# A change to a kernel

A Trainium2 kernel in raw Bass. Each change is traced through the code before it is run; then its result is given, and at the end why.

## The inputs

From the reference program:

~~~python
kernel_name = 'mk_recurrent_d4_jaxref_r8_d4bd1c'
~~~

The reference program's inputs, by name, type and shape:

~~~text
L0_attn_x: float32 [8, 512, 128]
L0_attn_w_attn: float32 [384, 128]
L0_attn_w_proj: float32 [128, 128]
L0_ffn_gate_w: float32 [16, 128]
L0_ffn_expert_bias: float32 [16]
L0_ffn_w_gate: float32 [16, 128, 128]
L0_ffn_w_up: float32 [16, 128, 128]
L0_ffn_w_down: float32 [16, 128, 128]
L0_ffn_shared_gate_w: float32 [128, 128]
L0_ffn_shared_up_w: float32 [128, 128]
L0_ffn_shared_down_w: float32 [128, 128]
L1_attn_qkv_w: float32 [128, 384]
L1_attn_qkv_b: float32 [384]
L1_attn_out_w: float32 [128, 128]
L1_attn_out_b: float32 [128]
L1_ffn_Wg: float32 [8, 128]
L1_ffn_W1: float32 [8, 128, 512]
L1_ffn_W2: float32 [8, 512, 128]
L2_attn_Wq: float32 [128, 128]
L2_attn_Wk: float32 [128, 128]
L2_attn_Wv: float32 [128, 128]
L2_attn_Wo: float32 [128, 128]
L2_attn_bo: float32 [128]
L2_ffn_W_fc: float32 [512, 128]
L2_ffn_ln_w: float32 [512]
L2_ffn_ln_b: float32 [512]
L2_ffn_W_proj: float32 [128, 512]
L3_attn_Wq: float32 [128, 128]
L3_attn_bq: float32 [128]
L3_attn_Wk: float32 [128, 128]
L3_attn_bk: float32 [128]
L3_attn_Wv: float32 [128, 128]
L3_attn_bv: float32 [128]
L3_attn_Wo: float32 [128, 128]
L3_attn_bo: float32 [128]
L3_ffn_router_w: float32 [8, 128]
L3_ffn_w1: float32 [8, 512, 128]
L3_ffn_b1: float32 [8, 512]
L3_ffn_w2: float32 [8, 128, 512]
L3_ffn_b2: float32 [8, 128]
~~~

## The kernel

This version passes the check below. Parts that the changes do not touch are left out, as marked.

~~~python
from contextlib import ExitStack
import numpy as np
import concourse.bass as bass
from concourse import mybir
F32 = mybir.dt.float32
F32R = mybir.dt.float32r
BF16 = mybir.dt.bfloat16
ALU = mybir.AluOpType
ACT = mybir.ActivationFunctionType
AX = mybir.AxisListType
P = 128
D = 128
B, T = 8, 512
NB = T // P
H, HD = 16, 8
# ... lines 16 to 30 left out
        self.sem, self.per = sems.new(name), per
    def now(self, b, n):
        return (b + 1) * self.per + n
# ... lines 34 to 49 left out
        dve.tensor_scalar(m["xn"][:, i, :], block_of(m["x"], k, i), m["mean_var"][:, i, 0:1],
                          m["rstd"][:, i:i + 1], ALU.subtract, ALU.mult).then_inc(s["xn"].sem, 1)
def prep_gpsimd(pool, s, m, k):
    pool.wait_ge(s["mean_var"].sem, s["mean_var"].now(k, NB))
    pool.sem_inc(m["passed"], 1)
    pool.tensor_scalar(m["var_eps"][:, :], m["mean_var"][:, :, 1], LN_EPS, 1.0, ALU.add,
                       ALU.mult).then_inc(s["var_eps"].sem, 1)
    pool.wait_ge(s["var_eps"].sem, s["var_eps"].now(k, 1))
    pool.tensor_tensor(m["rstd"][:, :], m["var_eps"][:, :], m["minus_half"][:, :],
                       ALU.pow).then_inc(s["rstd"].sem, 1)
def prep_tensor(pe, s, m, k, bank):
    pe.wait_ge(s["xn"].sem, s["xn"].now(k, NB))
# ... lines 62 to 71 stand in the diff
                      ALU.subtract).then_inc(s["xnT_lo"].sem, 1)
PREP = dict(stats=NB, mean_var=NB, var_eps=1, rstd=1, xn=NB, xnT_ps=1, xnT=1, xnT_hi=1, xnT_lo=1)
def prep_tiles(m, sb):
    m["stats"] = sb("stats", [P, NB, 6], F32)
    m["mean_var"] = sb("mean_var", [P, NB, 2], F32)
    m["var_eps"] = sb("var_eps", [P, NB], F32)
    m["rstd"] = sb("rstd", [P, NB], F32)
    m["xn"] = sb("xn", [P, NB, D], F32)
    m["xnT"] = sb("xnT", [P, T], F32)
    m["xnT_hi"] = sb("xnT_hi", [P, T], F32R)
    m["xnT_lo"] = sb("xnT_lo", [P, T], F32R)
def product3(pe, out, w_hi, w_lo, m):
    pe.matmul(out, w_hi, m["xnT_hi"][:, :], start=True, stop=False)
    pe.matmul(out, w_lo, m["xnT_hi"][:, :], start=False, stop=False)
    return pe.matmul(out, w_hi, m["xnT_lo"][:, :], start=False, stop=True)
# ... lines 87 to 90 left out
E8, FC = 8, 4
# ... lines 92 to 97 left out
def softmax_layer(nc, layer, g, d):
    power_law = layer == 3
    with ExitStack() as ctx:
# ... lines 101 to 105 left out
        NPIECE = E8 * FC * P // 512
        wup_hi = sb("wup_hi", [P, E8 * FC * P], F32R)
        wup_lo = sb("wup_lo", [P, E8 * FC * P], F32R)
        wdn = sb("wdn", [P, E8, FC, D], F32)
        wqk_hi = sb("wqk_hi", [P, 2, 4, P], F32R)
        wqk_lo = sb("wqk_lo", [P, 2, 4, P], F32R)
        wv = sb("wv", [P, D], F32)
# ... lines 113 to 117 left out
        b1 = sb("b1", [P, E8, FC], F32)
# ... lines 119 to 150 left out
        NH = len(range(E8 * FC))
        s = signals(sems, layer, **PREP, qk_ps=8, qk_hi=8, qk_lo=8, qm=16, v_ps=1,
# ... lines 153 to 156 left out
                    up=NH, hid=NH, dn=NH, y_mul=E8, y=E8 - 1, gate=1, upd=1, updT=1, x_new=1)
# ... lines 158 to 164 left out
        w_down = sems.new(f"w_down_{layer}")
        block = ctx.enter_context(nc.Block())
        bank = g["bank"]
        QK_SPLITS = 4
        small = [(wv, d["wv"]), (wo, d["wo"]), (wr, d["wr"]), (bqk, d["bqk"]), (bv, d["bv"]),
# ... lines 170 to 173 left out
        N_SPLIT = QK_SPLITS + NPIECE
        N_PIECES = N_SPLIT + E8 * P // 512
        def piece(n):
            if n < QK_SPLITS:
# ... lines 178 to 180 left out
            if n < N_SPLIT:
                c = slice((n - QK_SPLITS) * 512, (n - QK_SPLITS + 1) * 512)
                return wup_hi[:, c], wup_lo[:, c], d["wup"][:, c]
            c = slice((n - N_SPLIT) * 512, (n - N_SPLIT + 1) * 512)
            return select[:, :, :].rearrange("k e p -> k (e p)")[:, c], None, d["select"][:, c]
        def staged(n):
            src = piece(n)[2]
            return stage[n % len(stage)][0:src.shape[0], 0:src.shape[1]]
        @block.sync
        def _(sync):
            for x in s.values():
                sync.sem_inc(x.sem, x.per)
            for tile, src in small:
                sync.dma_start(tile[:], src).then_inc(w_small, 16)
            for n in range(N_PIECES):
# ... lines 196 to 203 stand in the diff
            prep_gpsimd(pool, s, m, 0)
            fills = [(k4[96:P, :, :].bitcast(F32), 1.0), (qm[96:P, :, :].bitcast(F32), 0.0),
                     (neg_max[:, :, :], 0.0), (c_t[:, :].bitcast(F32), 0.0), (lg[:, :, :], -3e38),
                     (two[:, :, :], -3e38), (probs[:, :, 896:1024], 0.0),
                     (vs[:, :, :, :, :].bitcast(F32), 0.0)]
            for par in range(2):
                for j in range(4):
                    c = 64 * (1 - par) + 16 * j
                    fills.append((vs[:, par, :, j, c:c + 16].bitcast(F32), 1.0))
            pool.wait_ge(s["rstd"].sem, s["rstd"].now(0, 1))
            for n, (tile, value) in enumerate(fills):
                if n:
                    pool.wait_ge(setup, n)
                pool.memset(tile, value).then_inc(setup, 1)
            with pool.Fori(0, B) as b:
                def masked(h):
                    gr = h // 4
                    pool.wait_ge(s["qk_lo"].sem, s["qk_lo"].now(b, 2 * gr + 1))
# ... lines 222 to 241 left out
                for gr in range(4):
                    for h in range(4 * gr, 4 * gr + 4):
                        masked_max(h)
                    for h in range(4 * gr + 7, 4 * gr + 11):
                        if 8 <= h < H:
                            pool.wait_ge(s["qm_max"].sem, s["qm_max"].now(b, 4 * gr + 4))
                            masked(h)
                pool.wait_ge(s["qm_max"].sem, s["qm_max"].now(b, 16))
                prep_gpsimd(pool, s, m, b + 1)
                pool.wait_ge(s["gate"].sem, s["gate"].now(b, 1))
                pool.wait_ge(s["updT"].sem, s["updT"].before(b, 1))
                pool.tensor_tensor(upd[:, :], gate[:, :], s_t[:, :], ALU.mult)\
                    .then_inc(s["upd"].sem, 1)
# ... lines 255 to 261 stand in the diff
            act.wait_ge(w_small, N_SMALL)
            act.wait_ge(w_lo, N_SPLIT)
            act.wait_ge(setup, SETUP)
            with act.Fori(0, B) as b:
                act.preload_act_table_set(EXP_LN)
                for n in range(8):
                    a, gr = n % 2, n // 2
                    act.wait_ge(s["qk_ps"].sem, s["qk_ps"].now(b, n + 1))
                    if n == 0:
                        act.wait_ge(s["qm"].sem, s["qm"].before(b, 16))
                        act.wait_ge(s["s_ps"].sem, s["s_ps"].before(b, 48))
                    out = (k4 if a else q4)[0:96, gr, :]
                    act.activation(out, bank[3 + n % 4][0:96, :], ACT.Identity,
                                   bias=bqk[0:96, a, gr:gr + 1]).then_inc(s["qk_hi"].sem, 1)
                def router_exp():
                    act.wait_ge(s["route"].sem, s["route"].now(b, 12))
                    act.activation(lg_exp[:, :, :], lg_rel[:, :, :], ACT.Exp)\
                        .then_inc(s["lg_exp"].sem, 1)
                def max_to_sbuf(gr):
                    act.wait_ge(s["maxT"].sem, s["maxT"].now(b, gr + 1))
                    act.activation(q4[96:112, gr, :], bank[5][96:112, :], ACT.Copy)\
                        .then_inc(s["max_t"].sem, 1)
                def exps(h):
# ... lines 285 to 293 left out
                    for k, (lo, end) in enumerate(HALVES):
# ... lines 295 to 300 left out
                        act.activation(p_hi[:, h % 2, lo:end], probs[:, h % 2, lo:end], ACT.Copy)\
                            .then_inc(s["p_hi"].sem, 1)
                def denominator(gr):
                    rows = slice(64, 128) if gr % 2 == 0 else slice(0, 64)
                    act.wait_ge(s["pv"].sem, s["pv"].now(b, 4 * gr + 4))
                    if gr >= 2:
                        act.wait_ge(s["o_t"].sem, s["o_t"].now(b, gr - 1))
                    else:
                        act.wait_ge(s["o_t"].sem, s["o_t"].before(b, gr + 3))
                    act.activation(den_inv[rows, :], bank[6 + gr % 2][rows, :], ACT.Ln)\
                        .then_inc(s["den_ln"].sem, 1)
                    act.wait_ge(s["den_ln"].sem, s["den_ln"].now(b, gr + 1))
# ... lines 313 to 321 stand in the diff
                        denominator(h // 4 - 1)
                denominator(3)
                def hidden(n):
                    e, f = n // FC, n % FC
                    act.wait_ge(s["up"].sem, s["up"].now(b, n + 1))
                    if n >= 3:
                        act.wait_ge(s["dn"].sem, s["dn"].now(b, n - 2))
                    else:
                        act.wait_ge(s["dn"].sem, s["dn"].before(b, NH - 2 + n))
                    act.activation(hid[:, n % 3, :], bank[n % 3][:, :],
                                   ACT.Gelu if power_law else ACT.Silu,
                                   bias=b1[:, e, f:f + 1] if power_law else 0.0)\
                        .then_inc(s["hid"].sem, 1)
                hidden(0)
                hidden(1)
                act.wait_ge(s["s_ps_out"].sem, s["s_ps_out"].now(b, 1))
                act.wait_ge(s["upd"].sem, s["upd"].before(b, 1))
                act.activation(s_t[:, :], bank[6][:, :], ACT.Identity, bias=bo[:, 0:1])\
                    .then_inc(s["s_t"].sem, 1)
                act.wait_ge(s["cT_ps"].sem, s["cT_ps"].now(b, 1))
                act.wait_ge(s["c_ps"].sem, s["c_ps"].before(b, E8))
# ... lines 343 to 348 stand in the diff
                    if e:
                        act.wait_ge(s["y_mul"].sem, s["y_mul"].now(b, e))
# ... lines 351 to 357 stand in the diff
        def _(dve):
            prep_vector(dve, s, m, 0)
            prep_vector_lo(dve, s, m, 0, bank[7])
            dve.wait_ge(w_small, N_SMALL)
            dve.wait_ge(setup, SETUP)
            for n in range(N_SPLIT):
                dve.wait_ge(w_hi, n + 1)
                hi, lo, _ = piece(n)
                dve.tensor_tensor(lo, staged(n), hi.bitcast(F32), ALU.subtract).then_inc(w_lo, 1)
            dve.wait_ge(w_hi, N_PIECES)
            with dve.Fori(0, B) as b:
                def values():
                    dve.wait_ge(s["v_ps"].sem, s["v_ps"].now(b, 1))
                    dve.wait_ge(s["vs"].sem, s["vs"].before(b, 8))
                    dve.tensor_tensor(v_f[:, :, :],
                                      bank[7][:, :].rearrange("p (i e) -> p i e", i=NB),
                                      bv[:, :].unsqueeze(1).to_broadcast([P, NB, D]), ALU.add)\
                        .then_inc(s["v_f"].sem, 1)
                def group_values(gr):
                    dve.wait_ge(s["v_f"].sem, s["v_f"].now(b, 1))
                    if gr >= 2:
                        dve.wait_ge(s["pv"].sem, s["pv"].now(b, 4 * (gr - 1)))
                    else:
                        dve.wait_ge(s["pv"].sem, s["pv"].before(b, 4 * (gr + 3)))
                    par = gr % 2
                    v = v_f[:, :, 32 * gr:32 * gr + 32].rearrange("p i (j e) -> p i j e", j=4)
                    def part(at):
                        t0 = vs[:, par, 0, 0, 64 * par + at:64 * par + at + HD]
                        return bass.AP(tensor=t0.tensor, offset=t0.offset,
                                       ap=[t0.ap[0], [4 * P, NB], [P + 16, 4], [1, HD]])
                    dve.tensor_copy(part(0), v).then_inc(s["vs"].sem, 1)
                    dve.wait_ge(s["vs"].sem, s["vs"].now(b, 2 * gr + 1))
                    dve.tensor_tensor(part(HD), v, part(0).bitcast(F32), ALU.subtract)\
                        .then_inc(s["vs"].sem, 1)
                def route(n):
                    dve.wait_ge(s["route"].sem, s["route"].now(b, n))
                def route_top():
                    dve.wait_ge(s["lg_ps"].sem, s["lg_ps"].now(b, 1))
                    dve.tensor_copy(lg[:, :, 0:E8],
                                    bank[7][:, 0:NB * E8].rearrange("p (i e) -> p i e", i=NB))\
                        .then_inc(s["route"].sem, 1)
                    route(1)
                    dve.sem_inc(m["passed"], 1)
                    for i in range(NB):
                        dve.max(top[:, i, :], lg[:, i, :]).then_inc(s["route"].sem, 1)
                    route(5)
                    dve.tensor_copy(two[:, :, 0:2], top[:, :, 0:2]).then_inc(s["route"].sem, 1)
                    route(6)
                    dve.sem_inc(m["passed"], 1)
                    for i in range(NB):
                        dve.match_replace(rest[:, i, :], two[:, i, :], lg[:, i, :], 3e38)\
                            .then_inc(s["route"].sem, 1)
                    route(10)
                    dve.tensor_tensor(chosen[:, :, :], rest[:, :, 0:E8], lg[:, :, 0:E8],
                                      ALU.not_equal).then_inc(s["route"].sem, 1)
                    dve.tensor_tensor(lg_rel[:, :, :], lg[:, :, 0:E8],
                                      top[:, :, 0:1].to_broadcast([P, NB, E8]), ALU.subtract)\
                        .then_inc(s["route"].sem, 1)
                def route_rest():
                    dve.wait_ge(s["lg_exp"].sem, s["lg_exp"].now(b, 1))
                    dve.tensor_tensor(c_raw[:, :, :], lg_exp[:, :, :], chosen[:, :, :], ALU.mult)\
                        .then_inc(s["route"].sem, 1)
                    route(13)
                    dve.tensor_reduce(c_sum[:, :], c_raw[:, :, :], AX.X, ALU.add)\
                        .then_inc(s["route"].sem, 1)
                    route(14)
                    dve.reciprocal(c_inv[:, :], c_sum[:, :]).then_inc(s["route"].sem, 1)
                    route(15)
                    dve.wait_ge(s["cT_ps"].sem, s["cT_ps"].before(b, 1))
                    dve.tensor_tensor(c_tok[:, :, :], c_raw[:, :, :],
                                      c_inv[:, :].unsqueeze(2).to_broadcast([P, NB, E8]),
                                      ALU.mult).then_inc(s["route"].sem, 1)
                for n in range(8):
                    a, gr = n % 2, n // 2
                    rows = slice(64, 96) if a == 0 else slice(32, 64)
                    tile = (k4 if a else q4)[:, gr, :]
                    dve.wait_ge(s["qk_hi"].sem, s["qk_hi"].now(b, n + 1))
                    dve.scalar_tensor_tensor(out=tile[rows, :], in0=bank[3 + n % 4][rows, :],
                                             scalar=bqk[rows, a, gr:gr + 1],
                                             in1=tile[rows, :].bitcast(F32), op0=ALU.add,
# ... lines 438 to 446 stand in the diff
                            dve.wait_ge(s["maxT"].sem, s["maxT"].now(b, h // 4))
                        else:
                            dve.wait_ge(s["maxT"].sem, s["maxT"].before(b, 4))
                    for k, i in enumerate(reversed(range(NB))):
                        bk, lo, n = MAX_AT[i]
                        ready = 4 * h + (k + 1 if k < 2 else 4)
                        dve.wait_ge(s["max_ps"].sem, s["max_ps"].now(b, ready))
                        dve.tensor_reduce(neg_max[:, i, 96 + h:97 + h], bank[bk][:, lo:lo + n],
                                          AX.X, ALU.max, negate=True)\
                            .then_inc(s["neg_max"].sem, 1)
                def normalise(gr):
                    num = slice(64, 128) if gr % 2 else slice(0, 64)
                    den = slice(0, 64) if gr % 2 else slice(64, 128)
                    dve.wait_ge(s["den_inv"].sem, s["den_inv"].now(b, gr + 1))
                    if gr == 0:
                        dve.wait_ge(s["s_ps_out"].sem, s["s_ps_out"].before(b, 1))
                    dve.tensor_tensor(o_t[num, gr // 2, :], bank[6 + gr % 2][num, :],
                                      den_inv[den, :], ALU.mult).then_inc(s["o_t"].sem, 1)
                def lower(h):
                    for k, (lo, end) in enumerate(HALVES):
                        dve.wait_ge(s["p_hi"].sem, s["p_hi"].now(b, 2 * h + k + 1))
                        dve.tensor_tensor(p_lo[:, h % 2, lo:end], probs[:, h % 2, lo:end],
                                          p_hi[:, h % 2, lo:end].bitcast(F32), ALU.subtract)\
# ... lines 470 to 477 stand in the diff
                    if h % 4 == 2 and h > 4:
                        normalise(h // 4 - 1)
                        if h // 4 < 3:
                            group_values(h // 4 + 1)
                normalise(3)
                dve.wait_ge(s["c_hi"].sem, s["c_hi"].now(b, 1))
                dve.tensor_tensor(c_t[32:32 + E8, :], bank[7][0:E8, :],
# ... lines 485 to 490 stand in the diff
                        dve.wait_ge(s["gate"].sem, s["gate"].before(b, 1))
                    elif e > 1:
                        dve.wait_ge(s["y"].sem, s["y"].now(b, e - 1))
                    out = y_one[:, :] if e else acc[:, :]
                    if power_law:
                        dve.scalar_tensor_tensor(out=out, in0=bank[3 + e % 2][:, :],
                                                 scalar=b2[:, e:e + 1], in1=c_all[:, :],
                                                 op0=ALU.add, op1=ALU.mult)\
                            .then_inc(s["y_mul"].sem, 1)
                    else:
                        dve.tensor_tensor(out, bank[3 + e % 2][:, :], c_all[:, :], ALU.mult)\
                            .then_inc(s["y_mul"].sem, 1)
                    if e:
                        dve.wait_ge(s["y_mul"].sem, s["y_mul"].now(b, e + 1))
                        dve.tensor_tensor(acc[:, :], acc[:, :], y_one[:, :], ALU.add)\
# ... lines 506 to 512 stand in the diff
                                  ALU.add).then_inc(s["x_new"].sem, 1)
        @block.tensor
        def _(pe):
            prep_tensor(pe, s, m, 0, bank[7])
            pe.wait_ge(w_small, N_SMALL)
            pe.wait_ge(setup, SETUP)
            pe.wait_ge(w_lo, N_SPLIT)
            pe.wait_ge(w_hi, N_PIECES)
            def queries_keys(k, n):
                a, gr = n % 2, n // 2
                if n >= 4:
                    pe.wait_ge(s["qk_lo"].sem, s["qk_lo"].now(k, n - 3))
                elif n < 2:
                    pe.wait_ge(s["y_mul"].sem, s["y_mul"].before(k, E8 - 1 + n))
                elif n == 2:
# ... lines 528 to 532 left out
            def first_queries_keys(k):
                pe.wait_ge(s["xnT_hi"].sem, s["xnT_hi"].now(k, 1))
                pe.wait_ge(s["xnT_lo"].sem, s["xnT_lo"].now(k, 1))
                for n in range(3):
                    queries_keys(k, n)
            first_queries_keys(0)
            with pe.Fori(0, B) as b:
                pe.wait_ge(s["xnT"].sem, s["xnT"].now(b, 1))
                def per_block(w, n, signal):
                    for i in range(NB):
                        last = pe.matmul(bank[7][:, i * n:(i + 1) * n],
                                         m["xnT"][:, i * P:(i + 1) * P], w, start=True, stop=True)
                    last.then_inc(s[signal].sem, 1)
# ... lines 546 to 557 stand in the diff
                            pe.wait_ge(s["max_t"].sem, s["max_t"].now(b, h // 4))
                        pe.matmul(bank[bk][:, lo:lo + n], qm[0:96, h % 8, i * P:(i + 1) * P],
                                  k4[0:96, gr, 0:n], start=True, stop=False)
                        last = pe.matmul(bank[bk][:, lo + i * P:lo + (i + 1) * P],
                                         g["ident_bf"][:, :], g["causal_q"][:, :],
                                         start=False, stop=True)
                        last.then_inc(s["max_ps"].sem, 1)
                def transpose_max(gr):
                    pe.wait_ge(s["neg_max"].sem, s["neg_max"].now(b, 16 * gr + 16))
                    for i in range(NB):
                        last = pe.transpose(bank[5][0:112, i * P:(i + 1) * P], neg_max[:, i, :],
                                            g["ident"][:, :])
                    last.then_inc(s["maxT"].sem, 1)
                def scores(h):
                    gr = h // 4
                    pe.wait_ge(s["qm_max"].sem, s["qm_max"].now(b, h + 1))
                    for c, blocks in enumerate([(0,), (1,), (3, 2)]):
                        if h:
                            pe.wait_ge(s["probs"].sem, s["probs"].now(b, 3 * (h - 1) + c + 1))
                        else:
                            pe.wait_ge(s["hid"].sem, s["hid"].before(b, NH))
# ... lines 579 to 597 left out
                def times_values(h):
                    gr, par = h // 4, h // 4 % 2
                    if h % 4 == 0:
                        pe.wait_ge(s["vs"].sem, s["vs"].now(b, 2 * gr + 2))
                        if gr == 0:
                            pe.wait_ge(s["qk_lo"].sem, s["qk_lo"].now(b, 8))
                        elif gr == 1:
                            pe.wait_ge(s["route"].sem, s["route"].now(b, 1))
                        else:
                            pe.wait_ge(s["o_t"].sem, s["o_t"].now(b, gr - 1))
                    for k, (kb, q0, at) in enumerate(PV_AT):
                        n = T - q0
                        pe.wait_ge(s["p_lo"].sem, s["p_lo"].now(b, 2 * h + 1 + k // 2))
                        pe.matmul(bank[6 + par][:, q0:T], vs[:, par, kb, h % 4, :],
                                  p_hi[:, h % 2, at:at + n], start=h % 4 == 0 and k == 0,
                                  stop=False)
                        last = pe.matmul(bank[6 + par][:, q0:T], vs[:, par, kb, h % 4, :],
# ... lines 615 to 630 stand in the diff
                        max_scores(h + AHEAD_MAX)
                    if h:
# ... lines 633 to 639 stand in the diff
                    else:
                        pe.wait_ge(s["probs"].sem, s["probs"].now(b, 48))
                    c = slice(n * P, (n + 1) * P)
# ... lines 643 to 649 stand in the diff
                pe.matmul(bank[6][:, :], wo[:, 1, :], o_t[:, 1, :], start=False, stop=True)\
                    .then_inc(s["s_ps_out"].sem, 1)
                pe.wait_ge(s["route"].sem, s["route"].now(b, 16))
                for i in range(NB):
                    last = pe.transpose(bank[7][0:E8, i * P:(i + 1) * P], c_tok[:, i, :],
                                        g["ident"][:, :])
                last.then_inc(s["cT_ps"].sem, 1)
                def down(n):
                    e, f = n // FC, n % FC
                    pe.wait_ge(s["hid"].sem, s["hid"].now(b, n + 1))
                    if n == 0:
                        pe.wait_ge(w_down, 16)
                    if f == 0 and e >= 2:
                        pe.wait_ge(s["y_mul"].sem, s["y_mul"].now(b, e - 1))
                    elif n == 0:
                        pe.wait_ge(s["neg_max"].sem, s["neg_max"].now(b, 64))
                    pe.matmul(bank[3 + e % 2][:, :], wdn[:, e, f, :], hid[:, n % 3, :],
                              start=(f == 0), stop=(f == FC - 1)).then_inc(s["dn"].sem, 1)
                def spread(e):
                    if e:
                        pe.wait_ge(s["c_all"].sem, s["c_all"].now(b, e))
                    else:
                        pe.wait_ge(s["c_lo"].sem, s["c_lo"].now(b, 1))
                        pe.wait_ge(s["max_t"].sem, s["max_t"].now(b, 4))
                    pe.matmul(bank[5][:, :], select[:, e, :], c_t[:, :], start=True, stop=True)\
                        .then_inc(s["c_ps"].sem, 1)
# ... lines 676 to 682 stand in the diff
                    if n == 20:
                        prep_tensor(pe, s, m, b + 1, bank[7])
                down(NH - 2)
                down(NH - 1)
                first_queries_keys(b + 1)
                pe.wait_ge(s["upd"].sem, s["upd"].now(b, 1))
                for i in range(NB):
                    last = pe.transpose(bank[6][:, i * P:(i + 1) * P], upd[:, i * P:(i + 1) * P],
                                        g["ident"][:, :])
                last.then_inc(s["updT"].sem, 1)
E16 = 16
ROUTE_SCALE = 2.826
# ... lines 695 to 699 left out
def linear_tiles(m, sb):
    m["e_qk"] = sb("e_qk", [P, 2, 2 * D], F32)
    m["phi"] = sb("phi", [P, 2, 2 * D], F32)
    m["v_one"] = sb("v_one", [P, 2, H, HW], F32)
    m["u"] = sb("u", [P, NB, H * UW], F32)
    m["u_sum"] = sb("u_sum", [P, 2, H * UW], F32)
    m["w"] = sb("w", [P, H * UW], F32)
    m["num"] = sb("num", [P, H, HW], F32)
    m["den"] = sb("den", [P, H], F32)
    m["den_inv"] = sb("den_inv", [P, H], F32)
# ... lines 710 to 716 left out
def linear_scalar(act, s, m, b, i, bank):
# ... lines 718 to 725 left out
    act.activation(m["v_one"][:, i % 2, :, 0:HD],
                   qkv[:, 2 * D:3 * D].rearrange("p (h e) -> p h e", h=H), ACT.Copy)\
# ... lines 728 to 742 left out
def linear_vector_phi(dve, s, m, b, i, bank):
# ... lines 744 to 756 left out
    phi_k = phi[:, D:2 * D].rearrange("p (h d) -> p h d", h=H)
    shape = [P, H, HD, HW]
    dve.tensor_tensor(m["u"][:, i, :].rearrange("p (h d e) -> p h d e", h=H, d=HD),
# ... lines 760 to 762 left out
def linear_vector_out(dve, s, m, b, i, psum, eps):
# ... lines 764 to 774 left out
    dve.tensor_reduce(m["num"][:, :, :],
                      m["w"][:, :].rearrange("p (h d e) -> p h e d", h=H, d=HD), AX.X, ALU.add)\
# ... lines 777 to 785 left out
    dve.tensor_tensor(m["o"][:, i, :].rearrange("p (h e) -> p h e", h=H), m["num"][:, :, 0:HD],
                      m["den_inv"][:, :].unsqueeze(2).to_broadcast([P, H, HD]), ALU.mult)\
        .then_inc(s["o"].sem, 1)
def linear_tensor_qkv(pe, s, m, b, i, bank):
    if i >= 2:
        pe.wait_ge(s["phi"].sem, s["phi"].now(b, i - 1))
    pe.matmul(bank[4 + i % 2][:, 0:3 * D], m["xnT"][:, i * P:(i + 1) * P], m["wqkv"][:, :],
# ... lines 793 to 807 left out
def linear_layer(nc, layer, g, d):
    moe = layer == 0
    with ExitStack() as ctx:
# ... lines 811 to 816 left out
        bank, psum = g["bank"], g["psum"]
        names = dict(PREP, **LIN)
        small = [(m["wqkv"], d["wqkv"]), (m["wo"], d["wo"])]
        if moe:
            NE = E16 + 1
            wup_hi = sb("wup_hi", [P, NE, 2, P], F32R)
            wup_lo = sb("wup_lo", [P, NE, 2, P], F32R)
            wdn = sb("wdn", [P, NE, D], F32)
# ... lines 825 to 847 left out
            names.update(lg_ps=1, lg_exp=1, route=16, cT_ps=1, c_hi=1, c_lo=1, up=NE, silu=NE,
# ... lines 849 to 853 left out
        else:
# ... lines 855 to 878 left out
            names.update(up=4, hid=4, mean_ps=1, cen=4, sq=4, var_ps=1, var_eps_t=1, rstd_t=1,
# ... lines 880 to 889 left out
        w_down = sems.new(f"w_down_{layer}")
# ... lines 891 to 893 left out
        def _(sync):
# ... lines 895 to 898 left out
            if moe:
                for n in range(N_PIECES):
# ... lines 901 to 904 left out
                    if n == 0:
                        sync.dma_start(wdn[:], d["wdn"]).then_inc(w_down, 16)
# ... lines 907 to 928 left out
                prep_gpsimd(pool, s, m, b + 1)
                if not moe:
                    pool.wait_ge(s["var_eps_t"].sem, s["var_eps_t"].now(b, 1))
                    pool.wait_ge(s["z"].sem, s["z"].before(b, 4))
                    pool.tensor_tensor(rstd_t[:, :], var_eps_t[:, :], m["minus_half"][:, :],
                                       ALU.pow).then_inc(s["rstd_t"].sem, 1)
                pool.wait_ge(s["gate"].sem, s["gate"].now(b, 1))
                pool.wait_ge(s["s_t"].sem, s["s_t"].now(b, 1))
                last_use = s["updT" if moe else "x_new"]
                pool.wait_ge(last_use.sem, last_use.before(b, 1))
                pool.tensor_tensor(m["upd"][:, :], m["gate"][:, :], m["s_t"][:, :], ALU.mult)\
                    .then_inc(s["upd"].sem, 1)
# ... lines 941 to 947 stand in the diff
                act.preload_act_table_set(EXP_LN)
                linear_scalar(act, s, m, b, 0, bank)
                linear_scalar(act, s, m, b, 1, bank)
                if moe:
                    act.wait_ge(s["lg_ps"].sem, s["lg_ps"].now(b, 1))
                    act.activation(lg_exp[:, :, :], bank[6][:, 0:NB * E16]
                                   .rearrange("p (i e) -> p i e", i=NB), ACT.Exp, scale=-1.0)\
                        .then_inc(s["lg_exp"].sem, 1)
                linear_scalar(act, s, m, b, 2, bank)
                linear_scalar(act, s, m, b, 3, bank)
                act.wait_ge(s["oT_ps"].sem, s["oT_ps"].now(b, 1))
                act.activation(m["oT"][:, :], bank[6][:, :], ACT.Copy).then_inc(s["oT"].sem, 1)
                if moe:
                    act.wait_ge(s["s_ps_out"].sem, s["s_ps_out"].now(b, 1))
                    act.wait_ge(s["upd"].sem, s["upd"].before(b, 1))
                    act.activation(m["s_t"][:, :], bank[5][:, :], ACT.Copy)\
# ... lines 964 to 966 left out
                    act.activation(c_t[0:E16, :], bank[7][0:E16, :], ACT.Copy)\
                        .then_inc(s["c_hi"].sem, 1)
                    for e in range(NE):
                        act.wait_ge(s["up"].sem, s["up"].now(b, e + 1))
# ... lines 971 to 976 left out
                        if e < E16:
# ... lines 978 to 982 left out
                            act.activation(c_all[:, e % 2, :], bank[5][:, :], ACT.Copy)\
                                .then_inc(s["c_all"].sem, 1)
                else:
                    for c in range(4):
                        act.wait_ge(s["up"].sem, s["up"].now(b, c + 1))
                        if c == 0:
                            act.wait_ge(s["cen"].sem, s["cen"].before(b, 4))
                        act.activation(hid[:, c, :], bank[c][:, :], ACT.Gelu)\
                            .then_inc(s["hid"].sem, 1)
                    for c in range(4):
                        act.wait_ge(s["cen"].sem, s["cen"].now(b, c + 1))
                        if c == 0:
# ... lines 995 to 1001 stand in the diff
                    act.activation(m["gate"][:, :], bank[4][:, :], ACT.Silu)\
                        .then_inc(s["gate"].sem, 1)
                else:
                    act.wait_ge(s["z"].sem, s["z"].now(b, 4))
                    act.activation(m["gate"][:, :], z[:, :, :].rearrange("p i d -> p (i d)"),
                                   ACT.Silu).then_inc(s["gate"].sem, 1)
        def router(dve, b):
            def route(n):
                dve.wait_ge(s["route"].sem, s["route"].now(b, n))
            def done(ins):
                ins.then_inc(s["route"].sem, 1)
# ... lines 1013 to 1043 left out
        def experts(dve, b):
# ... lines 1045 to 1047 left out
            for e in range(NE):
# ... lines 1049 to 1052 left out
                elif e == 0:
                    dve.wait_ge(s["hid"].sem, s["hid"].before(b, E16))
                elif e >= 2:
# ... lines 1056 to 1059 left out
                if not shared:
# ... lines 1061 to 1064 left out
                    elif e == 0:
# ... lines 1066 to 1112 left out
            prep_vector(dve, s, m, b + 1)
            dve.wait_ge(s["var_ps"].sem, s["var_ps"].now(b, 1))
            dve.wait_ge(s["rstd_t"].sem, s["rstd_t"].before(b, 1))
            dve.tensor_scalar(var_eps_t[:, :], bank[6][:, 0:NB], LN_EPS, None, ALU.add)\
                .then_inc(s["var_eps_t"].sem, 1)
            dve.wait_ge(s["dn"].sem, s["dn"].now(b, 1))
            dve.wait_ge(s["rstd_t"].sem, s["rstd_t"].now(b, 1))
            dve.wait_ge(s["gate"].sem, s["gate"].before(b, 1))
            for i in range(NB):
                dve.scalar_tensor_tensor(out=z[:, i, :], in0=bank[4][:, i * P:(i + 1) * P],
                                         scalar=rstd_t[:, i:i + 1], in1=ffn_bias[:, :],
                                         op0=ALU.mult, op1=ALU.add).then_inc(s["z"].sem, 1)
        @block.vector
        def _(dve):
            prep_vector(dve, s, m, 0)
            prep_vector_lo(dve, s, m, 0, bank[7])
            dve.wait_ge(w_small, N_SMALL)
            dve.wait_ge(setup, 2)
            if moe:
                dve.tensor_copy(select[:, :, :].rearrange("k e p -> k (e p)"), select_raw[:, :])
            else:
                ternary_weights(dve)
            with dve.Fori(0, B) as b:
                linear_vector_phi(dve, s, m, b, 0, bank)
                linear_vector_phi(dve, s, m, b, 1, bank)
                if moe:
                    router(dve, b)
                for i in range(NB):
                    linear_vector_out(dve, s, m, b, i, psum, 1e-6 if moe else 1e-5)
                    if i + 2 < NB:
                        linear_vector_phi(dve, s, m, b, i + 2, bank)
                if moe:
                    experts(dve, b)
                else:
                    normed(dve, b)
                prep_vector_lo(dve, s, m, b + 1, bank[7])
                update = s["updT" if moe else "upd"]
                dve.wait_ge(update.sem, update.now(b, 1))
                xb = g["x"][:, bass.ds(b * NB, NB), :]
                dve.tensor_tensor(xb, xb, (bank[6] if moe else m["upd"])[:, :]
                                  .rearrange("p (i d) -> p i d", i=NB), ALU.add)\
                    .then_inc(s["x_new"].sem, 1)
        @block.tensor
        def _(pe):
            prep_tensor(pe, s, m, 0, bank[7])
            pe.wait_ge(w_small, N_SMALL)
            pe.wait_ge(setup, 2)
            if not moe:
                pe.wait_ge(ternary, 2)
                pe.matmul(bank[0][:, 0:2], g["ones"][:, :], abs_sum[:, :], start=True, stop=True)\
                    .then_inc(gamma_ps, 1)
# ... lines 1164 to 1169 left out
            with pe.Fori(0, B) as b:
                pe.wait_ge(s["xnT"].sem, s["xnT"].now(b, 1))
# ... lines 1172 to 1179 left out
                if moe:
                    pe.wait_ge(s["x_new"].sem, s["x_new"].before(b, 1))
                    for i in range(NB):
                        last = pe.matmul(bank[6][:, i * E16:(i + 1) * E16],
                                         m["xnT"][:, i * P:(i + 1) * P], wr[:, :],
# ... lines 1185 to 1213 left out
                pe.wait_ge(s["xnT_lo"].sem, s["xnT_lo"].now(b, 1))
                if moe:
# ... lines 1216 to 1221 left out
                    for e in range(NE + 1):
                        if e < NE:
# ... lines 1224 to 1228 left out
                            product3(pe, bank[2 * (e % 2) + 1][:, :], wup_hi[:, e, 1, :],
                                     wup_lo[:, e, 1, :], m).then_inc(s["up"].sem, 1)
# ... lines 1231 to 1238 left out
                        if e:
# ... lines 1240 to 1244 left out
                            if j == 0:
                                pe.wait_ge(w_down, 16)
                            pe.matmul(bank[4][:, :], wdn[:, j, :], hid[:, j % 2, :],
# ... lines 1248 to 1251 left out
                else:
                    pe.wait_ge(s["w"].sem, s["w"].now(b, NB))
                    for c in range(4):
                        pe.matmul(bank[c][:, :], wfc[:, c, :], m["xnT_hi"][:, :], start=True,
                                  stop=False)
                        pe.matmul(bank[c][:, :], wfc[:, c, :], m["xnT_lo"][:, :], start=False,
                                  stop=True).then_inc(s["up"].sem, 1)
# ... lines 1259 to 1289 left out
def constants():
    p = np.arange(P)
    head = np.zeros((P, H), np.float32)
    for h in range(H):
# ... lines 1294 to 1309 left out
def load_constants(nc, ctx, dram):
    def sb(name, shape, dt):
        return ctx.enter_context(nc.sbuf_tensor(name, shape, dt))
    psum = ctx.enter_context(nc.psum_tensor("psum", [P, 8, 512], F32))
# ... lines 1314 to 1320 left out
    g["head_mask"] = sb("head_mask", [P, H], F32)
# ... lines 1322 to 1386 left out
def lay_out(a):
# ... lines 1388 to 1401 left out
    up = np.concatenate([a["L0_ffn_w_up"], a["L0_ffn_shared_up_w"][None]])
    down = np.concatenate([a["L0_ffn_w_down"], a["L0_ffn_shared_down_w"][None]])
    r["l0_wup"] = c(np.stack([gate, up], 1).transpose(3, 0, 1, 2).reshape(D, -1))
# ... lines 1405 to 1414 left out
    r["l1_wdn"] = c(a["L1_ffn_W2"].reshape(E8, FC, P, D).transpose(2, 0, 1, 3))
# ... lines 1416 to 1428 left out
    r["l3_b1"] = c(a["L3_ffn_b1"].reshape(E8, FC, P).transpose(2, 0, 1))
    r["l3_wdn"] = c(a["L3_ffn_w2"].transpose(2, 0, 1).reshape(FC, P, E8, D).transpose(1, 2, 0, 3))
# ... lines 1431 to 1443 left out
~~~

## The check

Each version is built for the chip and then run in the instruction-level simulator with its race detector on. The run must end, and the outputs must be finite and agree with the reference within bounds. A version can fail by a data race, a semaphore race, a deadlock, NaN or inf, wrong values, a read of memory that it has not written, or a refusal by the build. The simulator fills memory that was never written with NaN and refuses most reads of bytes that still belong to an earlier tile. The race detector takes semaphore waits and drains, with what follows from them, as order. Queue order serves between TensorE's matmuls and transposes, except in the row-tile case below; on another engine it does not order a compute instruction's write after an earlier compute instruction's read, whatever the distance. It also counts as data races, when nothing orders them, two engines on one PSUM bank and 32-partition quadrant, reads included; two matmuls from different row tiles of one tiling mode into one bank and quadrant; and two Pool instructions in which different Q7 cores both read or both write the same 16 partitions, the cores being counted from each operand's start partition. A wait on an engine's compute instruction covers its earlier compute instructions. Most reads of SBUF or PSUM bytes last written under another tensor's name are refused, padding included.

## Change 1, to the kernel above

~~~diff
--- before.py
+++ after.py
@@ -62,10 +62,9 @@
     for i in range(NB):
         last = pe.transpose(bank[:, i * P:(i + 1) * P], m["xn"][:, i, :], m["ident"][:, :])
     last.then_inc(s["xnT_ps"].sem, 1)
-def prep_scalar(act, s, m, k, bank):
+def prep_scalar(act, s, m, k, bank, tile):
     act.wait_ge(s["xnT_ps"].sem, s["xnT_ps"].now(k, 1))
-    act.activation(m["xnT"][:, :], bank[:, :], ACT.Copy).then_inc(s["xnT"].sem, 1)
-    act.activation(m["xnT_hi"][:, :], bank[:, :], ACT.Copy).then_inc(s["xnT_hi"].sem, 1)
+    act.activation(m[tile][:, :], bank[:, :], ACT.Copy).then_inc(s[tile].sem, 1)
 def prep_vector_lo(dve, s, m, k, bank):
     dve.wait_ge(s["xnT_hi"].sem, s["xnT_hi"].now(k, 1))
     dve.tensor_tensor(m["xnT_lo"][:, :], bank[:, :], m["xnT_hi"][:, :].bitcast(F32),
@@ -196,8 +195,7 @@
                 if n >= len(stage):
                     sync.wait_ge(w_lo, n - len(stage) + 1)
                 sync.dma_start(staged(n), piece(n)[2]).then_inc(w_stage[n % len(stage)], 16)
-                if n == QK_SPLITS:
-                    sync.dma_start(wdn[:], d["wdn"]).then_inc(w_down, 16)
+            sync.dma_start(wdn[:], d["wdn"]).then_inc(w_down, 16)
         SETUP = 8 + 8
         @block.gpsimd
         def _(pool):
@@ -255,7 +253,8 @@
         @block.scalar
         def _(act):
             act.preload_act_table_set(EXP_LN)
-            prep_scalar(act, s, m, 0, bank[7])
+            prep_scalar(act, s, m, 0, bank[7], "xnT_hi")
+            prep_scalar(act, s, m, 0, bank[7], "xnT")
             for n in range(N_PIECES):
                 act.wait_ge(w_stage[n % len(stage)], 16 * (n // len(stage) + 1))
                 act.activation(piece(n)[0], staged(n), ACT.Copy).then_inc(w_hi, 1)
@@ -313,9 +312,10 @@
                     act.activation(den_inv[rows, :], den_inv[rows, :], ACT.Exp, scale=-1.0)\
                         .then_inc(s["den_inv"].sem, 1)
                 max_to_sbuf(0)
-                router_exp()
                 for h in range(H):
                     exps(h)
+                    if h == 2:
+                        router_exp()
                     if h % 4 == 2 and h + 4 < H:
                         max_to_sbuf(h // 4 + 1)
                     if h % 4 == 1 and h > 4:
@@ -343,6 +343,9 @@
                 act.activation(c_t[0:E8, :], bank[7][0:E8, :], ACT.Copy).then_inc(s["c_hi"].sem, 1)
                 for e in range(E8):
                     for f in range(FC):
+                        if e * FC + f == NH - 1:
+                            act.wait_ge(s["up"].sem, s["up"].now(b, NH))
+                            prep_scalar(act, s, m, b + 1, bank[7], "xnT_hi")
                         if e or f >= 2:
                             hidden(e * FC + f)
                     act.wait_ge(s["c_ps"].sem, s["c_ps"].now(b, e + 1))
@@ -351,7 +354,7 @@
                     else:
                         act.wait_ge(s["y_mul"].sem, s["y_mul"].before(b, E8))
                     act.activation(c_all[:, :], bank[5][:, :], ACT.Copy).then_inc(s["c_all"].sem, 1)
-                prep_scalar(act, s, m, b + 1, bank[7])
+                prep_scalar(act, s, m, b + 1, bank[7], "xnT")
                 act.wait_ge(s["y"].sem, s["y"].now(b, E8 - 1))
                 act.activation(gate[:, :], acc[:, :], ACT.Silu).then_inc(s["gate"].sem, 1)
         @block.vector
@@ -438,9 +441,6 @@
                                              op1=ALU.subtract).then_inc(s["qk_lo"].sem, 1)
                     if n == 3:
                         values()
-                group_values(0)
-                group_values(1)
-                route_top()
                 def neg_maxima(h):
                     if h % 4 == 0:
                         if h:
@@ -470,8 +470,13 @@
                             .then_inc(s["p_lo"].sem, 1)
                 for h in range(AHEAD_MAX):
                     neg_maxima(h)
-                route_rest()
+                group_values(0)
+                group_values(1)
                 for h in range(H):
+                    if h == 1:
+                        route_top()
+                    if h == 4:
+                        route_rest()
                     if h + AHEAD_MAX < H:
                         neg_maxima(h + AHEAD_MAX)
                     lower(h)
@@ -485,6 +490,8 @@
                                   c_t[0:E8, :].bitcast(F32), ALU.subtract)\
                     .then_inc(s["c_lo"].sem, 1)
                 for e in range(E8):
+                    if e == E8 - 1:
+                        prep_vector_lo(dve, s, m, b + 1, bank[7])
                     dve.wait_ge(s["dn"].sem, s["dn"].now(b, FC * (e + 1)))
                     dve.wait_ge(s["c_all"].sem, s["c_all"].now(b, e + 1))
                     if e == 0:
@@ -506,7 +513,6 @@
                             .then_inc(s["y"].sem, 1)
                     if e == 2:
                         prep_vector(dve, s, m, b + 1)
-                prep_vector_lo(dve, s, m, b + 1, bank[7])
                 dve.wait_ge(s["updT"].sem, s["updT"].now(b, 1))
                 xb = g["x"][:, bass.ds(b * NB, NB), :]
                 dve.tensor_tensor(xb, xb, bank[6][:, :].rearrange("p (i d) -> p i d", i=NB),
@@ -546,12 +552,12 @@
                 def max_scores(h):
                     gr = h // 4
                     pe.wait_ge(s["qm"].sem, s["qm"].now(b, h + 1))
-                    if h == 0:
-                        pe.wait_ge(s["qk_lo"].sem, s["qk_lo"].now(b, 8))
                     for k, i in enumerate(reversed(range(NB))):
                         bk, lo, n = MAX_AT[i]
                         n = max(n, 256)
-                        if h and k < 3:
+                        if h == 0 and k < 3:
+                            pe.wait_ge(s["qk_lo"].sem, s["qk_lo"].now(b, 5 + k))
+                        elif k < 3:
                             pe.wait_ge(s["neg_max"].sem,
                                        s["neg_max"].now(b, 4 * (h - 1) + (k + 1 if k < 2 else 4)))
                         if h and h % 4 == 0 and k == 2:
@@ -615,16 +621,15 @@
                                          p_lo[:, h % 2, at:at + n], start=False,
                                          stop=h % 4 == 3 and k == 3)
                     last.then_inc(s["pv"].sem, 1)
+                per_block(wv[:, :], D, "v_ps")
                 for n in range(3, 8):
                     queries_keys(b, n)
-                    if n == 3:
-                        per_block(wv[:, :], D, "v_ps")
                 pe.wait_ge(s["v_f"].sem, s["v_f"].now(b, 1))
                 per_block(wr[:, :], E8, "lg_ps")
                 for h in range(4):
                     max_scores(h)
+                max_scores(4)
                 transpose_max(0)
-                max_scores(4)
                 for h in range(H):
                     scores(h)
                     if h + AHEAD_MAX < H:
@@ -633,7 +638,6 @@
                         times_values(h - 1)
                     if h % 4 == 2 and h + 4 < H:
                         transpose_max(h // 4 + 1)
-                times_values(H - 1)
                 def up(n):
                     if n >= 3:
                         pe.wait_ge(s["hid"].sem, s["hid"].now(b, n - 2))
@@ -643,7 +647,9 @@
                     product3(pe, bank[n % 3][:, :], wup_hi[:, c], wup_lo[:, c], m)\
                         .then_inc(s["up"].sem, 1)
                 AHEAD = 3
-                for n in range(AHEAD):
+                up(0)
+                times_values(H - 1)
+                for n in range(1, AHEAD):
                     up(n)
                 pe.wait_ge(s["o_t"].sem, s["o_t"].now(b, 4))
                 pe.matmul(bank[6][:, :], wo[:, 0, :], o_t[:, 0, :], start=True, stop=False)
@@ -676,7 +682,7 @@
                 for n in range(NH):
                     if n >= AHEAD:
                         up(n)
-                    if n % FC == 2:
+                    if n % FC == 3:
                         spread(n // FC)
                     if n >= 2:
                         down(n - 2)
@@ -941,7 +947,8 @@
         @block.scalar
         def _(act):
             act.preload_act_table_set(EXP_LN)
-            prep_scalar(act, s, m, 0, bank[7])
+            prep_scalar(act, s, m, 0, bank[7], "xnT_hi")
+            prep_scalar(act, s, m, 0, bank[7], "xnT")
             act.wait_ge(w_small, N_SMALL)
             act.wait_ge(setup, 2)
             with act.Fori(0, B) as b:
@@ -995,7 +1002,8 @@
                             act.wait_ge(s["var_ps"].sem, s["var_ps"].before(b, 1))
                         act.activation(sq[:, c, :], cen[:, c, :], ACT.Square)\
                             .then_inc(s["sq"].sem, 1)
-                prep_scalar(act, s, m, b + 1, bank[7])
+                prep_scalar(act, s, m, b + 1, bank[7], "xnT_hi")
+                prep_scalar(act, s, m, b + 1, bank[7], "xnT")
                 act.wait_ge(s["upd"].sem, s["upd"].before(b, 1))
                 if moe:
                     act.wait_ge(s["dn"].sem, s["dn"].now(b, NE))
~~~

### Trace

1. The hunks, in order.
 - `prep_scalar` gains `tile` and does one copy of `bank` per call into `m[tile]`, signalling `s[tile]`. It touches bank 7, xnT, xnT_hi.
 - Softmax sync: the `wdn` DMA moves behind the piece loop (w_down).
 - Softmax scalar prologue: two calls, xnT_hi then xnT.
 - ACT `router_exp()` moves from before the head loop to after `exps(2)`.
 - ACT xnT_hi for b+1 moves before `hidden(31)`, behind `up` 32; xnT stays after the expert loop.
 - DVE `group_values(0/1)` move behind the first `neg_maxima`, `route_top` to h == 1, `route_rest` to h == 4.
 - DVE `prep_vector_lo` for b+1 moves to e == 7.
 - PE `max_scores(0)` waits for qk_lo 5, 6, 7 instead of 8.
 - PE: `per_block(wv)` precedes the loop over n = 3..7, and `max_scores(4)` precedes `transpose_max(0)`.
 - PE: `up(0)` precedes `times_values(15)`, and `spread` moves to n % 4 == 3.
 - Linear layers: both prologue and loop tail call `prep_scalar` twice, xnT_hi first.

2. Prologue of any layer, signals with per = 1. `sync` adds 1 to each in the softmax layer, and `now(0, 1)` = 1 + 1 = 2. PE transposes into bank 7 and raises xnT_ps to 2. ACT waits for it and issues A1: bank 7 to xnT_hi, xnT_hi to 2. The next call waits for the same xnT_ps value, already met, and issues A2: bank 7 to xnT, xnT to 2. DVE in `prep_vector_lo` runs `dve.wait_ge(s["xnT_hi"].sem, s["xnT_hi"].now(k, 1))` and then V: `tensor_tensor(m["xnT_lo"], bank, m["xnT_hi"]...)`, which reads bank 7.

3. Is A2 ordered against V? V waits for A1 only, and A2 stands after A1 on ACT, so the wait does not cover A2. A2 waits only for xnT_ps, which PE raises before A1. Nothing in A2's path waits for xnT_lo. Both read all 128 partitions of bank 7, hence all four quadrants. In the old order A2's copy came first and the wait for xnT_hi covered it, so the bank had one reader at a time. The Trainium skill's PSUM page says ScalarE and VectorE on one bank and quadrant at once collide even when both only read, and colliding readers mostly get wrong data. The check counts this pair as a data race. This is a finding: the pair is unordered on every schedule.

4. The same pair in the linear layers: the prologue is `prep_scalar(..., "xnT_hi")` followed directly by `"xnT"`, and `prep_vector_lo(dve, s, m, 0, bank[7])` follows on DVE. The result is identical. In their loop tail ACT again issues both copies back to back while DVE does `prep_vector_lo(dve, s, m, b + 1, bank[7])`. ACT has no wait between the copies that depends on DVE's V.

5. Softmax loop tail: ACT's xnT_hi copy comes before `hidden(31)`, and xnT comes after `c_all` of e = 7. DVE reads bank 7 at the top of e == 7, before its wait for dn 32. Is xnT here ordered after V? Before the xnT copy ACT waits for `c_ps` 8 and `y_mul` 7. y_mul 7 belongs to e = 6, and DVE issues V after that, so V may still run when xnT reads. The pair is open here too. The overwrite of xnT_hi itself is safe: `up` 32 covers every `product3` of b.

6. Does xnT_lo get overwritten under a reader? V waits for xnT_hi of b+1, which ACT issued after `up` 32, the last product that reads xnT_lo. Closed by `act.wait_ge(s["up"].sem, s["up"].now(b, NH))`.

7. PE order: `max_scores(4)` now comes before `transpose_max(0)`. For h = 4, k = 2 the condition `if h and h % 4 == 0 and k == 2` holds, and PE waits for `max_t` now(b, 1). That increment comes from ACT's `max_to_sbuf(0)`, which first waits for `maxT` now(b, 1). Only `transpose_max(0)` raises maxT, and it stands later on the same PE queue. Can an earlier increment fill it? The softmax prologue gives `per`, and at b = 0 the wait needs per + 1, so none can. PE stops at the first trip of a softmax layer's loop. This is a second finding, a certain hang on its own.

8. `max_scores(0)` with qk_lo 5, 6, 7: queries use banks `3 + n % 4`, so n = 4, 5, 6, 7 use 3, 4, 5, 6. Three waits for 5, 6, 7 free banks 3, 4, 5. The bank order of `MAX_AT` is left out, so the match cannot be confirmed; k4 of group 0 is written by n = 1, covered by 5.

9. `wdn` DMA: it is issued last on sync, and `down(0)` waits for w_down 16. The piece loop waits for w_lo, which DVE supplies from w_hi without needing wdn. No cycle. In `per_block(wv)` the output goes to bank 7, whose earlier readers are covered partly by the xnT wait; V is a DVE read, covered through `first_queries_keys`, which waits for xnT_lo. Closed.

10. Router moves: `route_top` at h == 1 raises route to 12 before ACT's `router_exp` after `exps(2)`. `exps(2)` needs PE scores of head 2. `times_values(4)` waits for route 1, produced at h == 1, earlier than needed. `route_rest` at h == 4 waits for lg_exp, issued after `exps(2)`. No cycle seen here. `group_values(0)` sits behind the `neg_maxima` calls, and `times_values(0)` needs vs 2; with step 7 present DVE would also stall if AHEAD_MAX exceeds 4, because `neg_maxima(4)` waits for maxT.

11. `spread` at n % 4 == 3: e = 7 is spread at n = 31, after `up(31)`. ACT's `c_ps` wait of e = 7 follows `hidden(31)`. `up(0)` before `times_values(15)` uses bank 0 behind a wait for probs 48, which ACT's exps supply without needing PV of head 15. Both close.

12. Ranking. The bank 7 read pair of steps 2 to 4 stands in every layer's prologue, before any loop starts, and it is unordered on every schedule. The hang of step 7 is also certain but needs the first trip of a softmax layer, after that layer's own prologue already holds the race. The race is met first whichever layer runs first. The forecast is a data race between ACT's xnT copy and DVE's xnT_lo subtraction on bank 7, with the PE hang as the alternative if the report came from the stall instead.

Verdict before the run: it fails with a data race (chance of passing: 2 in 100).

### Result

The version failed with a data race.

~~~text
PsumBankConflict: PSUM bank conflict (core 0): DVE READ(psum) and the earlier Activation READ(psum) both use PSUM bank 7, partitions 0-31, and nothing orders them: the earlier instruction is Activation instruction #10 and engine DVE is only synchronized with Activation instructions through #9.
Prior Instruction I-332 : ACT Activation wait:S[xnT_ps_0]>=2 out=[dt.float32@xnT_0_set:[[512, 128], [1, 512]]] in=[dt.float32@psum_set+3584:[[4096, 128], [1, 512]], 0, 1, 0] func=ActivationFunctionType.Copy  update:S[xnT_0]++1
Current Instruction I-608 : DVE TensorTensor wait:S[xnT_hi_0]>=2 out=[dt.float32r@xnT_lo_0_set:[[512, 128], [1, 512]]] in=[dt.float32@psum_set+3584:[[4096, 128], [1, 512]], dt.float32@xnT_hi_0_set:[[512, 128], [1, 512]]] op=AluOpType.subtract  update:S[xnT_lo_0]++1
~~~

## Trying a fix

Steps 2 to 5 found it: `I-332` is A2, `I-608` is V, and DVE's `xnT_hi_0` wait reaches only Activation #9. The xnT copy needs `xnT_lo`, supplied inside `prep_scalar` for every caller. Step 7's hang is mended too: `transpose_max(0)` must precede `max_scores(4)`.

~~~diff
--- before.py
+++ after.py
@@ -65,4 +65,6 @@
 def prep_scalar(act, s, m, k, bank, tile):
     act.wait_ge(s["xnT_ps"].sem, s["xnT_ps"].now(k, 1))
+    if tile == "xnT":
+        act.wait_ge(s["xnT_lo"].sem, s["xnT_lo"].now(k, 1))
     act.activation(m[tile][:, :], bank[:, :], ACT.Copy).then_inc(s[tile].sem, 1)
 def prep_vector_lo(dve, s, m, k, bank):
@@ -629,6 +631,6 @@
                 for h in range(4):
                     max_scores(h)
+                transpose_max(0)
                 max_scores(4)
-                transpose_max(0)
                 for h in range(H):
                     scores(h)
~~~

The new wait puts ACT's second bank 7 read after DVE's subtraction, in prologues and loop tails alike. DVE needs only xnT_hi, issued earlier on ACT, so no printed cycle appears; the next xnT_lo increment follows the wait through the next xnT_hi. PE can raise maxT before it needs max_t. The left-out `MAX_AT` order and the left-out waits of the linear tail remain the risks, and they weigh modestly. Chance of passing: 83 in 100.

The patched version passed the check.

The run confirms that both repairs together satisfy the check; neither was run alone, and the patched version was not run on a chip. The wait cures the race at all callers of `prep_scalar`. It gives up any overlap between the xnT copy and DVE's subtraction, which one bank cannot allow. Putting `transpose_max(0)` back before `max_scores(4)` undoes that one reorder of the change. No other printed place needs mending.

## Why change 1 failed

The rule is the check's: two engines reading one PSUM bank and quadrant must be ordered, and a wait on an engine's compute instruction covers its earlier compute instructions, not later ones. Before the change the xnT copy stood ahead of the copy that DVE waits for, so that wait covered both.

The hang's rule is that a wait cannot be met by an increment that only later work on the same queue brings about. Before the change `transpose_max(0)` stood ahead of `max_scores(4)`.

A chip would be harmed if the reads overlap: the Trainium skill's PSUM page measures ScalarE and VectorE reads on one bank and quadrant raising `PSUM_COLLISION`, with colliding readers mostly getting wrong data.

The trace in hindsight. Steps 2 and 3 decided it, and both hold.

The result settles that the layer 0 prologue is met first. It does not show the softmax tail pair of step 5, which no run reached unrepaired.

The hang of step 7 holds in the code. No run reached it either, and the patched version restores the order, so it lacks it.

Step 8 left the order in `MAX_AT` open, which rests on left-out lines. Step 10 left the value of `AHEAD_MAX` open; its definition is left out, but the printed calls give 5, since `max_scores(0)` to `max_scores(4)` come before the head loop and the loop goes on with `max_scores(h + AHEAD_MAX)`. The patched version keeps the qk_lo waits of 5, 6, 7 and passed with them.

To carry over. When two copies out of one PSUM bank swap places or are split apart, check which copy each other engine's wait names: a copy issued after the signalling one is not covered by that wait, and two unordered reads by different engines on one bank and quadrant already conflict.
